# A change to a kernel

A Trainium2 kernel in raw Bass. Each change is traced through the code before it is run; then its result is given, and at the end why.

## The inputs

From the reference program:

~~~python
kernel_name = 'mk_dlrm_tower_d1_rec_r8_83f2f5'
~~~

The reference program's inputs, by name, type and shape:

~~~text
dense_ctx: float32 [1024, 16]
ids: int32 [1024, 39]
tbl_0: float32 [1000, 16]
tbl_1: float32 [12500, 16]
tbl_2: float32 [1250, 16]
tbl_3: float32 [125000, 16]
tbl_4: float32 [12500, 16]
tbl_5: float32 [1250, 16]
tbl_6: float32 [1250, 16]
tbl_7: float32 [125000, 16]
tbl_8: float32 [1000, 16]
tbl_9: float32 [1000, 16]
tbl_10: float32 [12500, 16]
tbl_11: float32 [1000, 16]
tbl_12: float32 [1250, 16]
tbl_13: float32 [1000, 16]
tbl_14: float32 [125000, 16]
tbl_15: float32 [1250, 16]
tbl_16: float32 [125000, 16]
tbl_17: float32 [125000, 16]
tbl_18: float32 [1250, 16]
tbl_19: float32 [125000, 16]
tbl_20: float32 [1250, 16]
tbl_21: float32 [1250, 16]
tbl_22: float32 [1250, 16]
tbl_23: float32 [12500, 16]
tbl_24: float32 [125000, 16]
tbl_25: float32 [125000, 16]
tbl_26: float32 [1250, 16]
tbl_27: float32 [1250, 16]
tbl_28: float32 [12500, 16]
tbl_29: float32 [12500, 16]
tbl_30: float32 [1000, 16]
tbl_31: float32 [125000, 16]
tbl_32: float32 [12500, 16]
tbl_33: float32 [1000, 16]
tbl_34: float32 [1250, 16]
tbl_35: float32 [12500, 16]
tbl_36: float32 [1250, 16]
tbl_37: float32 [1250, 16]
tbl_38: float32 [125000, 16]
W_top1: float32 [272, 512]
b_top1: float32 [512]
W_top2: float32 [512, 256]
b_top2: float32 [256]
W_top3: float32 [256, 1]
L0_rec_W0: float32 [1521, 128]
L0_rec_W1: float32 [2496, 128]
L0_rec_W2: float32 [2496, 128]
L0_rec_b0: float32 [128]
L0_rec_b1: float32 [128]
L0_rec_b2: float32 [128]
~~~

## The kernel

This version passes the check below.

~~~python
from contextlib import ExitStack
import concourse.bass as bass
from concourse import mybir
F32 = mybir.dt.float32
F32R = mybir.dt.float32r
I32 = mybir.dt.int32
U32 = mybir.dt.uint32
ALU = mybir.AluOpType
ACT = mybir.ActivationFunctionType
P = 128
B, F, D = 1024, 39, 16
L, H = 128, 64
DENSE = 16
COLS = B * D
CH = 512
QS = 4
BC = CH // D
FL = P // BC
GATHERS = -(-F // FL)
CHUNKS = COLS // CH
BLOCKS = CHUNKS // QS
SHIFTS = (F + 1) // 2
SPT = P // F
SPARE = P - SPT * F
SELF0 = F - SPARE
NEAR, FAR = 6, 13
LEFT = 64
T0 = -(-SHIFTS // SPT)
QUADS = 4
R = P // QUADS
TX = -(-F // QUADS)
T1 = 2 * TX
XROWS = F + SPT * T0 - 1
M1, M2 = 512, 256
NAT, DSPLIT, PSPLIT = range(3)
KINDS = "NSQ"
EARLY = 4
RING = (4, 2, 4)
class Job:
    def __init__(self, layer, t0, n, kind):
        self.layer, self.t0, self.n, self.kind = layer, t0, n, kind
        self.split = kind != NAT
        self.parts = LEFT if layer == 0 and t0 == T0 - 1 else P
        self.tx, self.turned = t0 % TX, t0 // TX
        assert layer == 0 or self.tx + n <= TX
JOBS = {0: "0N2 2S2 4N2 6N1",
        1: "0N2 2Q2 4N2 10S2 12Q2 14Q2 6S2 8N2 16S2 18Q2",
        2: "8N2 0Q2 2N2 4Q2 6N2 10S2 12Q2 14Q2 16S2 18Q2"}
FIRST = "0N2 2N2 4N2 6N1"
SHIFT_ENDS = (2, 4, 6, T0)
QUAD_ENDS = (4, 6, TX)
SELF_LOADS = SPT + 1
SHIFT_LOADS = (SPT + 1, SPT, SPT, 2)
QUAD_LOADS = (QUADS, QUADS, QUADS + 1)
QUAD_FIELDS = [list(range(0, 10)), list(range(10, 19)) + [9], list(range(19, 29)), list(range(29, 39))]
def layer_jobs(layer, jobs=None):
    jobs = [Job(layer, int(g[:-2]), int(g[-1]), KINDS.index(g[-2])) for g in (jobs or JOBS[layer]).split()]
    tiles = sorted(t for j in jobs for t in range(j.t0, j.t0 + j.n))
    assert tiles == list(range(T0 if layer == 0 else T1))
    return jobs
def spans(ends):
    return list(zip((0,) + ends[:-1], ends))
def plan():
    first, chunk = layer_jobs(0, FIRST), layer_jobs(1) + layer_jobs(0) + layer_jobs(2)
    per = []
    for kind in (NAT, DSPLIT, PSPLIT):
        n = 0
        for j in first:
            if j.kind == kind:
                j.n_before = n
                n += 1
        start = n
        for j in chunk:
            if j.kind == kind:
                j.n_before = n
                n += 1
        per.append(n - start)
        assert per[kind] * QS % RING[kind] == 0
    return first, chunk, per
def cin_tower(nc, ids, bases, table, dense_t, w_top1, b_top1, w_top2, b_top2, w_top3,
              w0a, w0b, w1, w2, b0, b1, b2, out):
    first_jobs, chunk_jobs, PER = plan()
    n1, n0 = len(layer_jobs(1)), len(layer_jobs(0))
    jobs1, jobs0, jobs2 = chunk_jobs[:n1], chunk_jobs[n1:n1 + n0], chunk_jobs[n1 + n0:]
    x_dram = nc.dram_tensor("x_rows", (CHUNKS, XROWS, CH), F32, kind="Internal").ap()
    with ExitStack() as ctx:
        def sb(name, shape, dt=F32):
            return ctx.enter_context(nc.sbuf_tensor(name, shape, dt))
        def pb(name):
            return ctx.enter_context(nc.psum_tensor(name, [P, CH], F32))
        def sem(name):
            return ctx.enter_context(nc.semaphore(name))
        bases_sb = sb("bases_sb", [P, GATHERS], I32)
        rows_all = sb("rows_all", [P, CHUNKS, GATHERS], I32)
        rows_now = [sb(f"rows_now{i}", [P, GATHERS], I32) for i in range(2)]
        emb = [sb(f"emb{i}", [P, GATHERS * D]) for i in range(QS)]
        x_self = sb("x_self", [P, CH])
        x_shift = sb("x_shift", [P, T0, CH])
        x_quad = [sb(f"x_quad{i}", [P, TX, CH]) for i in range(2)]
        kinds = (NAT, DSPLIT, PSPLIT)
        z_nat = [sb(f"z_nat{i}", [P, 2, CH]) for i in range(RING[NAT])]
        z_pool = [sb(f"z_pool{i}", [P, 2, CH]) for i in range(RING[PSPLIT])]
        z_hi, z_lo = [None] * 3, [None] * 3
        for k in (DSPLIT, PSPLIT):
            z_hi[k] = [sb(f"z_hi{k}_{i}", [P, 2, CH], F32R) for i in range(RING[k])]
            z_lo[k] = [sb(f"z_lo{k}_{i}", [P, 2, CH], F32R) for i in range(RING[k])]
        r01 = [sb(f"r01_{i}", [P, CH]) for i in range(2)]
        r2 = sb("r2", [P, CH])
        sum01 = sb("sum01", [P, BC + B])
        sum2 = sb("sum2", [P, BC + B])
        bias = [sb(f"bias{i}", [P, 1]) for i in range(3)]
        all_jobs = layer_jobs(0) + layer_jobs(1) + layer_jobs(2)
        split_jobs = [j for j in all_jobs if j.split]
        s_at, n_split = {}, 0
        for j in split_jobs:
            s_at[j.layer, j.t0] = n_split
            n_split += j.n
        W_AT = (0, T0, T0 + T1)
        w_all = sb("w_all", [P, T0 + 2 * T1, L])
        w_hi = sb("w_hi", [P, n_split, L], F32R)
        w_lo = sb("w_lo", [P, n_split, L], F32R)
        stage = x_quad[1][:].rearrange("p t (a l) -> p (t a) l", l=L)
        w0_a, w0_b = stage[:, 0:T0, :], stage[:, T0:2 * T0, :]
        def w_of(j):
            return w_all[0:j.parts, W_AT[j.layer] + j.t0:W_AT[j.layer] + j.t0 + j.n, :]
        def w_part(w, j):
            return w[0:j.parts, s_at[j.layer, j.t0]:s_at[j.layer, j.t0] + j.n, :]
        wt1 = x_shift[:, 0:3, :]
        wt2 = x_shift[:, 3:5, :].rearrange("p a (k n) -> p (a k) n", n=M2)
        y_sb = x_shift[0:1, 5:7, :].rearrange("p a n -> p (a n)")
        wt3 = x_self[:, 0:M2 // P]
        bt1 = x_self[:, 8:8 + M1 // P]
        bt2 = x_self[:, 16:16 + M2 // P]
        hid1 = [x_quad[0][:, s * 4:(s + 1) * 4, :] for s in range(2)]
        dense = [x_quad[0][g * R:g * R + DENSE, 8:10, :].rearrange("p t n -> p (t n)") for g in range(QUADS)]
        wt1_dense = [wt1[g * R:g * R + DENSE, 2, :] for g in range(QUADS)]
        hid2 = z_pool
        ps = [pb("ps_layer0"), pb("ps_layer1"), pb("ps_layer2")]
        h = [pb("h_straight"), pb("h_turned")]
        z_ps = ctx.enter_context(nc.psum_tensor("z_ps", [P, 2, CH], F32))
        self_ps = pb("self_ps")
        ps_m = [self_ps, ps[0], h[0], h[1]]
        ids_in = sem("ids_in")
        small_in = sem("small_in")
        w0_in = sem("w0_in")
        w_in = [sem("w1_in"), sem("w2_in")]
        w0_made = sem("w0_made")
        w_hi_made = sem("w_hi_made")
        w_split_made = sem("w_split_made")
        shift_cleared = sem("shift_cleared")
        rows_made = sem("rows_made")
        rows_copied = sem("rows_copied")
        emb_in = [sem(f"emb_in{i}") for i in range(QS)]
        x_stored = sem("x_stored")
        x_self_in = sem("x_self_in")
        x_shift_in = [sem(f"x_shift_in{g}") for g in range(len(SHIFT_ENDS))]
        self_made = sem("self_made")
        x_quad_in = [[sem(f"x_quad_in{i}_{g}") for g in range(len(QUAD_ENDS))] for i in range(2)]
        z_made = [sem(f"z_made{k}") for k in kinds]
        hi_made = [sem(f"hi_made{k}") for k in kinds]
        lo_made = [sem(f"lo_made{k}") for k in kinds]
        z_used = [sem(f"z_used{k}") for k in kinds]
        h_made = [sem("h1_made"), sem("h2_made")]
        ps0_free = sem("ps0_free")
        r01_made = sem("r01_made")
        r01_used = sem("r01_used")
        r2_made = sem("r2_made")
        r2_used = sem("r2_used")
        top_in = sem("top_in")
        ps_m_made = sem("ps_m_made")
        ps_m_read = sem("ps_m_read")
        out_stored = sem("out_stored")
        ps_free = [ps0_free, r01_made, r2_made]
        passed = {nc.sync: sem("sp_passed"), nc.scalar: sem("act_passed"), nc.gpsimd: sem("pool_passed"), nc.tensor: sem("pe_passed")}
        TOP = M1 // P + M2 // P + 1
        AHEAD = 2
        N_HIDDEN2 = 2 * (M1 // P)
        N_Y = N_HIDDEN2 + 2 * (M2 // P)
        WRAPS = -(-(XROWS - F) // GATHERS)
        X_STORE = 16 * (FL + WRAPS)
        def place(job, c):
            absent = job.layer == 2 and type(c) is int and c == CHUNKS - 1
            return job.n_before - absent * sum(j.kind == job.kind for j in jobs0)
        def count(job, c):
            return place(job, c) + 1 if c is None else c * PER[job.kind] + place(job, c) + 1
        def ring(job, c, q):
            return (place(job, c) + (0 if c is None else q * PER[job.kind])) % RING[job.kind]
        def wait_made(eng, job, c):
            wait_apart(eng, z_made[job.kind], count(job, c))
        def wait_used(eng, job, c):
            eng.wait_ge(z_used[job.kind], count(job, c) + RING[job.kind])
        def wait_apart(eng, s, value):
            eng.wait_ge(s, value)
            eng.sem_inc(passed[eng], 1)
        def blocks(eng, body):
            with eng.Fori(0, BLOCKS - 1) as i:
                body(i, False)
            body(BLOCKS - 1, True)
        def x_rows(row0, dims, c):
            (_, run) = dims[-1]
            return bass.AP(x_dram.tensor, c * (XROWS * CH) + row0 * CH,
                           [[s * CH, n] for s, n in dims[:-1]] + [[1, run * CH]])
        def z_of(job, c, q):
            if job.kind == DSPLIT:
                return z_ps[0:job.parts, 0:job.n, :]
            z = z_nat if job.kind == NAT else z_pool
            return z[ring(job, c, q)][0:job.parts, 0:job.n, :]
        def part(z, job, c, q):
            return z[job.kind][ring(job, c, q)][0:job.parts, 0:job.n, :]
        def top_bank(n):
            return ps_m[n % 2] if n < AHEAD else ps_m[(n - AHEAD) % 4]
        def x_tiles(j, q):
            return x_quad[q % 2][:, j.tx:j.tx + j.n, :]
        def store_rows(eng, c, slot, first, end, fields):
            for fl in fields:
                n = min(GATHERS, end - first - fl * GATHERS)
                dst = bass.AP(x_dram.tensor, c * (XROWS * CH) + (first + fl * GATHERS) * CH,
                              [[D, BC], [CH, n], [1, D]])
                eng.dma_start(dst, emb[slot][fl * BC:(fl + 1) * BC, 0:n * D].rearrange(
                    "b (m d) -> b m d", d=D)).then_inc(x_stored, 16)
        block = ctx.enter_context(nc.Block())
        @block.sync
        def _(sp):
            sp.dma_start(rows_all[:], ids).then_inc(ids_in, 16)
            sp.dma_start(bases_sb[:], bases).then_inc(ids_in, 16)
            sp.dma_start(w0_a, w0a).then_inc(w0_in, 16)
            sp.dma_start(w0_b, w0b).then_inc(w0_in, 16)
            for w, at, w_sem in ((w1, W_AT[1], w_in[0]), (w2, W_AT[2], w_in[1])):
                sp.dma_start(w_all[:, at:at + T1, :], w).then_inc(w_sem, 16)
            for i, b in enumerate((b0, b1, b2)):
                sp.dma_start(bias[i][:], b.rearrange("(p o) -> p o", o=1)).then_inc(small_in, 16)
            def emb_there(i, q):
                wait_apart(sp, emb_in[q % QS], 16 * GATHERS * (i + q // QS + 1))
            def store_x(c, q):
                store_rows(sp, c, q % QS, 0, F, range(FL))
                store_rows(sp, c, q % QS, F, XROWS, range(WRAPS))
            def load_self(c):
                for j in range(SPT):
                    rows = slice(j * F, (j + 1) * F)
                    sp.dma_start(x_self[rows], x_rows(0, [[1, F], [1, 1]], c)).then_inc(x_self_in, 16)
                sp.dma_start(x_self[SPT * F:P], x_rows(SELF0, [[1, SPARE], [1, 1]], c)).then_inc(x_self_in, 16)
            def load_shift(c, g):
                t, end = spans(SHIFT_ENDS)[g]
                if end == T0:
                    left = x_shift[:, T0 - 1, :]
                    sp.dma_start(left[0:F], x_rows(FAR, [[1, F], [1, 1]], c)).then_inc(x_shift_in[g], 16)
                    sp.dma_start(left[F:LEFT], x_rows(NEAR, [[1, LEFT - F], [1, 1]], c)).then_inc(x_shift_in[g], 16)
                    return
                for j in range(SPT):
                    rows = slice(j * F, (j + 1) * F)
                    sp.dma_start(x_shift[rows, t:end].rearrange("p t n -> p (t n)"),
                                 x_rows(j * T0 + t, [[1, F], [1, end - t]], c)).then_inc(x_shift_in[g], 16)
                if t == 0:
                    sp.dma_start(x_shift[SPT * F:P, 0:2, :],
                                 x_rows(SELF0 - NEAR, [[1, SPARE], [2 * NEAR, 2], [1, 1]], c)).then_inc(x_shift_in[g], 16)
            def load_quad(c, q, g):
                t, end = spans(QUAD_ENDS)[g]
                for k in range(QUADS):
                    rows, fields = slice(k * R, (k + 1) * R), QUAD_FIELDS[k][t:end]
                    n = len(fields) if fields[-1] > fields[0] else len(fields) - 1
                    sp.dma_start(x_quad[q % 2][rows, t:t + n].rearrange("p t n -> p (t n)"),
                                 x_rows(fields[0], [[0, R], [1, n]], c)).then_inc(x_quad_in[q % 2][g], 16)
                    if n < len(fields):
                        sp.dma_start(x_quad[q % 2][rows, end - 1], x_rows(fields[-1], [[0, R], [1, 1]], c)
                                     ).then_inc(x_quad_in[q % 2][g], 16)
            def load_top():
                for k in range(2):
                    sp.dma_start(wt1[:, k, :], w_top1[k * P:(k + 1) * P, :]).then_inc(top_in, 16)
                for g in range(QUADS):
                    sp.dma_start(wt1_dense[g], w_top1[2 * P:, :]).then_inc(top_in, 16)
                    sp.dma_start(dense[g], dense_t).then_inc(top_in, 16)
                sp.dma_start(wt2, w_top2.rearrange("(k p) n -> p k n", p=P)).then_inc(top_in, 16)
                sp.dma_start(wt3, w_top3).then_inc(top_in, 16)
                sp.dma_start(bt1, b_top1).then_inc(top_in, 16)
                sp.dma_start(bt2, b_top2).then_inc(top_in, 16)
            shift_parts, quad_parts = range(len(SHIFT_ENDS)), range(len(QUAD_ENDS))
            emb_there(0, 0)
            store_rows(sp, 0, 0, 0, F, (0, 1))
            store_rows(sp, 0, 0, F, XROWS, (0,))
            sp.wait_ge(x_stored, X_STORE)
            load_self(0)
            sp.wait_ge(shift_cleared, 1)
            for g in shift_parts:
                load_shift(0, g)
            for g in quad_parts:
                load_quad(0, 0, g)
            for j in first_jobs:
                wait_made(sp, j, None)
            sp.wait_ge(x_stored, X_STORE * 2)
            load_self(1)
            for g in shift_parts:
                load_shift(1, g)
            sp.wait_ge(w0_made, 1)
            for g in quad_parts:
                load_quad(1, 1, g)
            def body(i, last):
                for q in range(QS):
                    c = i * QS + q
                    if last and q == QS - 1:
                        load_top()
                        break
                    two_on = not (last and q == QS - 2)
                    if two_on:
                        emb_there(i, q + 2)
                        store_x(c + 2, q + 2)
                    for j in jobs0:
                        wait_made(sp, j, c)
                    if two_on:
                        wait_apart(sp, x_stored, X_STORE * (c + 3))
                        load_self(c + 2)
                        for g in shift_parts:
                            load_shift(c + 2, g)
                    for j in jobs2:
                        wait_made(sp, j, c)
                    if two_on:
                        for g in quad_parts:
                            load_quad(c + 2, q, g)
            blocks(sp, body)
            sp.wait_ge(ps_m_read, 2 * TOP)
            sp.dma_start(out.rearrange("b o -> o b"), y_sb).then_inc(out_stored, 16)
            sp.wait_ge(out_stored, 16)
        @block.gpsimd
        def _(pool):
            pool.sem_inc(lo_made[PSPLIT], RING[PSPLIT])
            pool.wait_ge(ids_in, 32)
            def add_bases(first, end):
                nc.gpsimd.tensor_tensor(
                    rows_all[:, first:end], rows_all[:, first:end],
                    bases_sb[:].rearrange("p (o m) -> p o m", o=1).broadcast_to([P, end - first, GATHERS]),
                    ALU.add).then_inc(rows_made, 1)
            def gather_rows(i, c, q):
                wait_apart(pool, x_stored, X_STORE * (c - 2))
                wait_apart(pool, emb_in[(q - 2) % QS], 16 * GATHERS * (i + (q - 2) // QS + 1))
                nc.gpsimd.tensor_copy(rows_now[q % 2][:], rows_all[:, bass.ds(c, 1), :].rearrange(
                    "p o m -> p (o m)")).then_inc(rows_copied, 1)
                wait_apart(pool, rows_copied, c - 2)
            def gather_piece(rows, slot, m):
                nc.gpsimd.indirect_dma_start(
                    out=emb[slot][:, m * D:(m + 1) * D], out_offset=None, in_=table,
                    in_offset=bass.IndirectOffsetOnAxis(ap=rows.bitcast(U32), axis=0),
                ).then_inc(emb_in[slot], 16)
            def gather(q, first, end):
                for m in range(first, end):
                    gather_piece(rows_now[q % 2][:, m:m + 1], q % QS, m)
            add_bases(0, 3)
            pool.wait_ge(rows_made, 1)
            for c in range(3):
                for m in range(GATHERS):
                    gather_piece(rows_all[:, c, m:m + 1], c, m)
                if c == 0:
                    add_bases(3, CHUNKS)
            pool.wait_ge(rows_made, 2)
            def split_lo(job, c, q):
                wait_apart(pool, hi_made[PSPLIT], count(job, c))
                nc.gpsimd.tensor_tensor(part(z_lo, job, c, q), z_of(job, c, q), part(z_hi, job, c, q).bitcast(F32),
                                        ALU.subtract).then_inc(lo_made[PSPLIT], 1)
            lo1 = [j for j in jobs1 if j.kind == PSPLIT]
            lo2 = [j for j in jobs2 if j.kind == PSPLIT]
            def body(i, last):
                for q in range(QS):
                    c = i * QS + q
                    more = not (last and q + 3 >= QS)
                    if more:
                        gather_rows(i, c + 3, q + 3)
                        gather(q + 3, 0, 1)
                    split_lo(lo1[0], c, q)
                    split_lo(lo1[1], c, q)
                    if more:
                        gather(q + 3, 1, 2)
                    split_lo(lo1[2], c, q)
                    if more:
                        gather(q + 3, 2, 5)
                    split_lo(lo1[3], c, q)
                    if more:
                        gather(q + 3, 5, GATHERS)
                    for j in lo2:
                        split_lo(j, c, q)
            blocks(pool, body)
        @block.scalar
        def _(act):
            for free in ps_free:
                act.sem_inc(free, 1)
            def round_w(layer):
                for j in split_jobs:
                    if j.layer == layer:
                        nc.scalar.activation(w_part(w_hi, j), w_of(j), ACT.Copy).then_inc(w_hi_made, 1)
            act.wait_ge(w0_made, 1)
            round_w(0)
            act.wait_ge(w_in[0], 16)
            round_w(1)
            act.wait_ge(emb_in[0], 16 * GATHERS)
            store_rows(nc.scalar, 0, 0, 0, F, (2, 3))
            store_rows(nc.scalar, 0, 0, F, XROWS, (1,))
            act.wait_ge(w_in[1], 16)
            round_w(2)
            act.wait_ge(small_in, 48)
            def split_hi(job, c, q):
                n, kind = count(job, c), job.kind
                act.wait_ge(z_made[kind], n)
                act.wait_ge(z_used[kind], n)
                nc.scalar.activation(part(z_hi, job, c, q), z_of(job, c, q), ACT.Copy).then_inc(hi_made[kind], 1)
            def copy_self(chunk):
                act.wait_ge(x_self_in, SELF_LOADS * 16 * (chunk + 1))
                nc.scalar.activation(self_ps[:], x_self[:], ACT.Copy).then_inc(self_made, 1)
            def relu_h(layer, last_job, c):
                wait_used(act, last_job, c)
                nc.scalar.activation(h[0][0:H, :], ps[layer][0:H, :], ACT.Relu, bias=bias[layer][0:H, :])
                nc.scalar.activation(h[0][H:P, :], ps[layer][0:H, :], ACT.Relu,
                                     bias=bias[layer][0:H, :]).then_inc(h_made[layer], 1)
            def relu_h_turned(layer):
                for k in range(QUADS):
                    g = slice((k + 1) % 2 * R, (k + 1) % 2 * R + R)
                    relu = nc.scalar.activation(h[1][k * R:(k + 1) * R, :], ps[layer][g, :], ACT.Relu,
                                                bias=bias[layer][g, :])
                relu.then_inc(h_made[layer], 1)
            def relu_direct0(c, q):
                act.wait_ge(r01_used, c + 1)
                nc.scalar.activation(r01[q % 2][0:H, :], ps[0][H:P, :], ACT.Relu,
                                     bias=bias[0][H:P, :]).then_inc(ps_free[0], 1)
            def relu_direct1(q):
                nc.scalar.activation(r01[q % 2][H:P, :], ps[1][H:P, :], ACT.Relu,
                                     bias=bias[1][H:P, :]).then_inc(r01_made, 1)
            def relu2(c):
                wait_used(act, jobs2[-1], c)
                act.wait_ge(r2_used, c + 1)
                nc.scalar.activation(r2[:], ps[2][:], ACT.Relu, bias=bias[2][:]).then_inc(r2_made, 1)
            def relu_top(n, to, bias_m, m):
                act.wait_ge(ps_m_made, n + 1)
                nc.scalar.activation(to, top_bank(n)[:], ACT.Relu, bias=bias_m[:, m:m + 1]).then_inc(ps_m_read, 1)
            splits1, splits0, splits2 = [[j for j in jobs if j.split] for jobs in (jobs1, jobs0, jobs2)]
            early = splits1[:EARLY]
            half2 = jobs2[len(jobs2) // 2 - 1]
            assert not half2.turned and all(j.turned for j in jobs2[len(jobs2) // 2:])
            copy_self(0)
            relu_h(0, first_jobs[-1], None)
            relu_h_turned(0)
            act.wait_ge(emb_in[1], 16 * GATHERS)
            store_rows(nc.scalar, 1, 1, 0, F, range(FL))
            store_rows(nc.scalar, 1, 1, F, XROWS, range(WRAPS))
            for j in early:
                split_hi(j, 0, 0)
            def body(i, last):
                for q in range(QS):
                    c = i * QS + q
                    end = last and q == QS - 1
                    split_hi(splits1[4], c, q)
                    if not end:
                        copy_self(c + 1)
                    relu_direct0(c, q)
                    for j in splits1[5:]:
                        split_hi(j, c, q)
                    if not end:
                        for j in splits0:
                            split_hi(j, c, q)
                    relu_h(1, jobs1[-1], c)
                    relu_h_turned(1)
                    split_hi(splits2[0], c, q)
                    relu_direct1(q)
                    if end:
                        act.wait_ge(top_in, 14 * 16)
                        for m in range(AHEAD):
                            relu_top(m, hid1[0][:, m, :], bt1, m)
                    for j in splits2[1:4]:
                        split_hi(j, c, q)
                    if not end:
                        act.wait_ge(z_made[half2.kind], count(half2, c))
                        relu_h(0, jobs0[-1], c)
                    for j in splits2[4:]:
                        split_hi(j, c, q)
                    if not end:
                        act.wait_ge(z_made[jobs2[-1].kind], count(jobs2[-1], c))
                        relu_h_turned(0)
                        for j in early[:3]:
                            split_hi(j, c + 1, q + 1)
                    relu2(c)
                    if not end:
                        for j in early[3:]:
                            split_hi(j, c + 1, q + 1)
            blocks(act, body)
            for n in range(AHEAD, N_HIDDEN2):
                half_b, m = n // (M1 // P), n % (M1 // P)
                relu_top(n, hid1[half_b][:, m, :], bt1, m)
            for n in range(N_HIDDEN2, N_Y):
                half_b, m = (n - N_HIDDEN2) // (M2 // P), (n - N_HIDDEN2) % (M2 // P)
                relu_top(n, hid2[half_b][:, m, :], bt2, m)
            for half_b in range(2):
                n = N_Y + half_b
                act.wait_ge(ps_m_made, n + 1)
                nc.scalar.activation(y_sb[:, half_b * CH:(half_b + 1) * CH], top_bank(n)[0:1, :],
                                     ACT.Copy).then_inc(ps_m_read, 1)
        @block.vector
        def _(dve):
            dve.sem_inc(lo_made[DSPLIT], 1)
            dve.sem_inc(r01_used, 1)
            nc.vector.memset(r2[:], 0.0)
            nc.vector.memset(r01[1][:], 0.0)
            nc.vector.memset(x_shift[P - R:P, 2:T0 - 1, :], 0.0).then_inc(shift_cleared, 1)
            dve.wait_ge(w0_in, 32)
            nc.vector.tensor_tensor(w_all[:, 0:T0, :], w0_a, w0_b, ALU.add).then_inc(w0_made, 1)
            def split_w_lo(jobs):
                for j in jobs:
                    dve.wait_ge(w_hi_made, split_jobs.index(j) + 1)
                    nc.vector.tensor_tensor(w_part(w_lo, j), w_of(j), w_part(w_hi, j).bitcast(F32),
                                            ALU.subtract).then_inc(w_split_made, 1)
            def product(job, c, q, x, h):
                if job.kind == NAT:
                    dve.wait_ge(z_used[NAT], count(job, c))
                elif job.kind == PSPLIT:
                    dve.wait_ge(lo_made[PSPLIT], count(job, c))
                else:
                    dve.wait_ge(lo_made[DSPLIT], count(job, c))
                nc.vector.tensor_tensor(z_of(job, c, q), x,
                                        h.rearrange("p (o n) -> p o n", o=1).broadcast_to([job.parts, job.n, CH]),
                                        ALU.mult).then_inc(z_made[job.kind], 1)
            def split_lo(job, c, q):
                dve.wait_ge(hi_made[DSPLIT], count(job, c))
                nc.vector.tensor_tensor(part(z_lo, job, c, q), z_of(job, c, q), part(z_hi, job, c, q).bitcast(F32),
                                        ALU.subtract).then_inc(lo_made[DSPLIT], 1)
            def layer(jobs, c, q, wait_for, ahead_of={}):
                pending = None
                for k, j in enumerate(jobs):
                    wait_for(j)
                    if k in ahead_of:
                        ahead_of[k]()
                    assert not (pending and j.kind == DSPLIT)
                    if j.layer == 0:
                        product(j, c, q, x_shift[0:j.parts, j.t0:j.t0 + j.n, :], self_ps[0:j.parts])
                    else:
                        product(j, c, q, x_tiles(j, q), h[j.turned][:])
                    if pending:
                        split_lo(pending, c, q)
                    pending = j if j.kind == DSPLIT else None
                assert not pending
            def sum_dims(total, r, made, made_before, used, c):
                dve.wait_ge(made, made_before)
                nc.vector.tensor_reduce(total[:, bass.ds(c * BC, BC)], r[:].rearrange("p (b d) -> p b d", d=D),
                                        mybir.AxisListType.X, ALU.add).then_inc(used, 1)
            def layer0(jobs, c, q, chunk, ahead_of={}):
                def wait_x(j):
                    if j is jobs[0]:
                        dve.wait_ge(self_made, chunk + 1)
                    for g, (t, end) in enumerate(spans(SHIFT_ENDS)):
                        if j.t0 == t:
                            dve.wait_ge(x_shift_in[g], SHIFT_LOADS[g] * 16 * (chunk + 1))
                layer(jobs, c, q, wait_x, ahead_of)
            split_w_lo(split_jobs)
            layer0(first_jobs, None, 0, 0)
            def body(i, last):
                for q in range(QS):
                    c = i * QS + q
                    def wait1(j):
                        if j.tx == 0:
                            dve.wait_ge(h_made[0], 2 * c + 1 + j.turned)
                        for g, (t, end) in enumerate(spans(QUAD_ENDS)):
                            if j.t0 == t:
                                dve.wait_ge(x_quad_in[q % 2][g], QUAD_LOADS[g] * 16 * (QS // 2 * i + q // 2 + 1))
                    def wait2(j):
                        if j is jobs2[0] or j is jobs2[len(jobs2) // 2]:
                            dve.wait_ge(h_made[1], 2 * c + 1 + j.turned)
                    def sum2_before():
                        sum_dims(sum2, r2, r2_made, c + 1, r2_used, c)
                    def sum01_before():
                        sum_dims(sum01, r01[(q + 1) % 2], r01_made, c + 1, r01_used, c)
                    layer(jobs1, c, q, wait1, {7: sum2_before})
                    if not (last and q == QS - 1):
                        layer0(jobs0, c, q, c + 1, {2: sum01_before})
                    else:
                        sum01_before()
                    layer(jobs2, c, q, wait2)
            blocks(dve, body)
            sum_dims(sum01, r01[(CHUNKS + 1) % 2], r01_made, CHUNKS + 1, r01_used, CHUNKS)
            sum_dims(sum2, r2, r2_made, CHUNKS + 1, r2_used, CHUNKS)
        @block.tensor
        def _(pe):
            for k in kinds:
                pe.sem_inc(z_used[k], RING[k])
            def contract(jobs, c, q, bank, free=None, opens=True, closes=True):
                if opens:
                    pe.wait_ge(ps_free[bank], free)
                for j in jobs:
                    n, rows = count(j, c), j.parts
                    k = ring(j, c, q)
                    def tile(w, at, v, t, first=False, last=False):
                        return nc.tensor.matmul(ps[bank][:], w[0:rows, at + t, :], v[0:rows, t, :],
                                                start=opens and first and j is jobs[0] and t == 0,
                                                stop=closes and last and j is jobs[-1] and t == j.n - 1)
                    if j.split:
                        s, hi, lo = s_at[j.layer, j.t0], z_hi[j.kind][k], z_lo[j.kind][k]
                        pe.wait_ge(hi_made[j.kind], n)
                        for t in range(j.n):
                            tile(w_hi, s, hi, t, first=True)
                            tile(w_lo, s, hi, t)
                        pe.wait_ge(lo_made[j.kind], n + (RING[PSPLIT] if j.kind == PSPLIT else 1))
                        for t in range(j.n):
                            mm = tile(w_hi, s, lo, t, last=True)
                    else:
                        pe.wait_ge(z_made[NAT], n)
                        for t in range(j.n):
                            mm = tile(w_all, W_AT[j.layer] + j.t0, z_nat[k], t, first=True, last=True)
                    mm.then_inc(z_used[j.kind], 1)
            def contract_side_by_side(left, j, c, q):
                assert left.kind == j.kind == NAT and j.n == 2 and j.tx + j.n == TX and not j.turned
                z_left, z, w2_at = z_nat[ring(left, c, q)], z_nat[ring(j, c, q)], W_AT[2] + j.t0
                pe.wait_ge(z_made[NAT], count(left, c))
                pe.wait_ge(ps_free[2], c + 1)
                pe.wait_ge(z_made[NAT], count(j, c))
                nc.tensor.matmul(ps[0][:], w_all[0:LEFT, left.t0, :], z_left[0:LEFT, 0, :], start=False, stop=True)
                nc.tensor.matmul(ps[2][:], w_all[LEFT:P, w2_at + 1, :], z[LEFT:P, 1, :], start=True, stop=False)
                nc.tensor.matmul(ps[2][:], w_all[:, w2_at, :], z[:, 0, :], start=False, stop=False
                                 ).then_inc(z_used[NAT], 2)
            pe.wait_ge(w0_made, 1)
            contract(first_jobs, None, 0, 0, 1)
            for w_sem in w_in:
                pe.wait_ge(w_sem, 16)
            pe.wait_ge(w_split_made, len(split_jobs))
            def top(n, terms, first=True, last=True):
                if first and AHEAD <= n < AHEAD + 2:
                    pe.wait_ge(ps_m_read, n - 1)
                elif first and n >= AHEAD + 4:
                    pe.wait_ge(ps_m_read, n - 3)
                for k, (w, v) in enumerate(terms):
                    mm = nc.tensor.matmul(top_bank(n)[0:w.shape[-1], :], w, v, start=first and k == 0,
                                          stop=last and k == len(terms) - 1)
                if last:
                    mm.then_inc(ps_m_made, 1)
            def from_dense(half_b, m, g):
                return [(wt1_dense[g][:, m * P:(m + 1) * P], dense[g][:, half_b * CH:(half_b + 1) * CH])]
            def maps01(half_b, m):
                return [(wt1[:, 0, m * P:(m + 1) * P], sum01[:, BC + half_b * CH:BC + (half_b + 1) * CH])]
            def maps2(half_b, m):
                return [(wt1[:, 1, m * P:(m + 1) * P], sum2[:, BC + half_b * CH:BC + (half_b + 1) * CH])]
            def dense1(groups):
                for n in groups:
                    top(n, from_dense(n // (M1 // P), n % (M1 // P), n % (M1 // P)), last=False)
            def sums1(n):
                half_b, m = n // (M1 // P), n % (M1 // P)
                top(n, maps01(half_b, m) + maps2(half_b, m), first=False)
            def hidden2(half_b):
                pe.wait_ge(ps_m_read, (half_b + 1) * (M1 // P))
                for m in range(M2 // P):
                    top(N_HIDDEN2 + half_b * (M2 // P) + m,
                        [(wt2[:, k, m * P:(m + 1) * P], hid1[half_b][:, k, :]) for k in range(M1 // P)])
            def y(half_b):
                pe.wait_ge(ps_m_read, N_HIDDEN2 + (half_b + 1) * (M2 // P))
                top(N_Y + half_b, [(wt3[:, k:k + 1], hid2[half_b][:, k, :]) for k in range(M2 // P)])
            def body(i, last):
                for q in range(QS):
                    c = i * QS + q
                    contract(jobs1, c, q, 1, c + 1)
                    if not (last and q == QS - 1):
                        contract(jobs0[:-1], c, q, 0, c + 2, closes=False)
                        contract_side_by_side(jobs0[-1], jobs2[0], c, q)
                        contract(jobs2[1:], c, q, 2, opens=False)
                    else:
                        pe.wait_ge(top_in, 14 * 16)
                        pe.wait_ge(r2_used, CHUNKS // 2 + 2)
                        pe.wait_ge(r01_used, CHUNKS // 2 + 2)
                        pe.wait_ge(ps0_free, CHUNKS + 1)
                        dense1(range(AHEAD))
                        for n in range(AHEAD):
                            sums1(n)
                        contract(jobs2, c, q, 2, c + 1)
            blocks(pe, body)
            dense1(range(AHEAD, AHEAD + 4))
            for n in range(AHEAD, M1 // P):
                sums1(n)
            pe.wait_ge(r01_used, CHUNKS + 2)
            pe.wait_ge(r2_used, CHUNKS + 1)
            for n in range(M1 // P, AHEAD + 4):
                sums1(n)
            dense1(range(AHEAD + 4, N_HIDDEN2))
            for n in range(AHEAD + 4, N_HIDDEN2):
                sums1(n)
            hidden2(0)
            hidden2(1)
            y(0)
            y(1)
def pair_rows():
    import numpy as np
    a = np.full((T0, P), -1)
    b = np.full((T0, P), -1)
    seen = set()
    def put(t, row, f, g):
        if (min(f, g), max(f, g)) not in seen:
            seen.add((min(f, g), max(f, g)))
            a[t, row] = f * F + g
            if f != g:
                b[t, row] = g * F + f
    for t in range(T0 - 1):
        for j in range(SPT):
            for f in range(F):
                put(t, j * F + f, f, (f + j * T0 + t) % F)
    for f in range(F):
        put(T0 - 1, f, f, (f + FAR) % F)
    for f in range(LEFT - F):
        put(T0 - 1, F + f, f, f + NEAR)
    for i in range(SPARE):
        put(0, SPT * F + i, SELF0 + i, SELF0 + i - NEAR)
        put(1, SPT * F + i, SELF0 + i, (SELF0 + i + NEAR) % F)
    assert len(seen) == F * (F + 1) // 2
    return a, b
def kernel(**inputs):
    import numpy as np
    import concourse.bacc as bacc
    from concourse.bass_utils import run_bass_kernel_spmd
    nc = bacc.Bacc("TRN2", target_bir_lowering=False, num_devices=1)
    arrays = {}
    def give(name, a):
        a = np.ascontiguousarray(a)
        arrays[name] = a
        return nc.dram_tensor(name, a.shape, mybir.dt.from_np(a.dtype), kind="ExternalInput").ap()
    w0 = np.asarray(inputs["L0_rec_W0"])
    w0 = np.concatenate([w0, np.zeros((1, L), w0.dtype)])
    pairs = [w0[rows].transpose(1, 0, 2) for rows in pair_rows()]
    def by_quads(w):
        w = w.reshape(F, H // R, R, L)
        out = np.zeros((2, QUADS, TX, R, L), w.dtype)
        for turned in range(2):
            for k, fields in enumerate(QUAD_FIELDS):
                out[turned, k] = w[fields, (k + turned) % 2]
        out[0, 0:2, TX - 1] = 0
        return out.transpose(1, 3, 0, 2, 4).reshape(P, T1, L)
    tables = [np.asarray(inputs[f"tbl_{f}"]) for f in range(F)]
    ids = np.asarray(inputs["ids"])
    spare = FL * GATHERS - F
    ids = np.concatenate([ids, np.zeros((B, spare), ids.dtype)], axis=1)
    ids = ids.reshape(CHUNKS, BC, FL, GATHERS).transpose(2, 1, 0, 3).reshape(P, CHUNKS, GATHERS)
    first = np.array([sum(t.shape[0] for t in tables[:f]) for f in range(F)] + [0] * spare, ids.dtype)
    first = np.broadcast_to(first.reshape(FL, 1, GATHERS), (FL, BC, GATHERS)).reshape(P, GATHERS)
    args = [
        give("ids", ids),
        give("bases", first),
        give("table", np.concatenate(tables)),
        give("dense_t", np.asarray(inputs["dense_ctx"]).T),
        give("w_top1", np.asarray(inputs["W_top1"])),
        give("b_top1", np.asarray(inputs["b_top1"]).reshape(M1 // P, P).T),
        give("w_top2", np.asarray(inputs["W_top2"])),
        give("b_top2", np.asarray(inputs["b_top2"]).reshape(M2 // P, P).T),
        give("w_top3", np.asarray(inputs["W_top3"]).reshape(M2 // P, P).T),
        give("w0a", pairs[0]),
        give("w0b", pairs[1]),
        give("w1", by_quads(np.asarray(inputs["L0_rec_W1"]))),
        give("w2", by_quads(np.asarray(inputs["L0_rec_W2"]))),
        give("b0", np.asarray(inputs["L0_rec_b0"])),
        give("b1", np.asarray(inputs["L0_rec_b1"])),
        give("b2", np.asarray(inputs["L0_rec_b2"])),
    ]
    out = nc.dram_tensor("y", (B, 1), F32, kind="ExternalOutput").ap()
    cin_tower(nc, *args, out)
    r = run_bass_kernel_spmd(nc, [arrays], core_ids=[0])
    return r.results[0]["y"]
~~~

## The check

Each version is built for the chip and then run in the instruction-level simulator with its race detector on. The run must end, and the outputs must be finite and agree with the reference within bounds. A version can fail by a data race, a semaphore race, a deadlock, NaN or inf, wrong values, a read of memory that it has not written, or a refusal by the build. The simulator fills memory that was never written with NaN and refuses most reads of bytes that still belong to an earlier tile. The race detector takes semaphore waits and drains, with what follows from them, as order. Queue order serves between TensorE's matmuls and transposes, except in the row-tile case below; on another engine it does not order a compute instruction's write after an earlier compute instruction's read, whatever the distance. It also counts as data races, when nothing orders them, two engines on one PSUM bank and 32-partition quadrant, reads included; two matmuls from different row tiles of one tiling mode into one bank and quadrant; and two Pool instructions in which different Q7 cores both read or both write the same 16 partitions, the cores being counted from each operand's start partition. A wait on an engine's compute instruction covers its earlier compute instructions. Most reads of SBUF or PSUM bytes last written under another tensor's name are refused, padding included.

## Change 1, to the kernel above

~~~diff
--- before.py
+++ after.py
@@ -135,6 +135,9 @@
         dense = [x_quad[0][g * R:g * R + DENSE, 8:10, :].rearrange("p t n -> p (t n)") for g in range(QUADS)]
         wt1_dense = [wt1[g * R:g * R + DENSE, 2, :] for g in range(QUADS)]
         hid2 = z_pool
+        wt2_hi, wt2_lo = [z[DSPLIT][0][:].rearrange("p a n -> p (a n)").rearrange("p (k n) -> p k n", n=M2)
+                          for z in (z_hi, z_lo)]
+        hid1_hi, hid1_lo = z_hi[PSPLIT], z_lo[PSPLIT]
         ps = [pb("ps_layer0"), pb("ps_layer1"), pb("ps_layer2")]
         h = [pb("h_straight"), pb("h_turned")]
         z_ps = ctx.enter_context(nc.psum_tensor("z_ps", [P, 2, CH], F32))
@@ -169,6 +172,8 @@
         top_in = sem("top_in")
         ps_m_made = sem("ps_m_made")
         ps_m_read = sem("ps_m_read")
+        top_hi_made = sem("top_hi_made")
+        top_lo_made = sem("top_lo_made")
         out_stored = sem("out_stored")
         ps_free = [ps0_free, r01_made, r2_made]
         passed = {nc.sync: sem("sp_passed"), nc.scalar: sem("act_passed"), nc.gpsimd: sem("pool_passed"), nc.tensor: sem("pe_passed")}
@@ -218,6 +223,11 @@
                               [[D, BC], [CH, n], [1, D]])
                 eng.dma_start(dst, emb[slot][fl * BC:(fl + 1) * BC, 0:n * D].rearrange(
                     "b (m d) -> b m d", d=D)).then_inc(x_stored, 16)
+        def load_self(eng, c):
+            for j in range(SPT):
+                rows = slice(j * F, (j + 1) * F)
+                eng.dma_start(x_self[rows], x_rows(0, [[1, F], [1, 1]], c)).then_inc(x_self_in, 16)
+            eng.dma_start(x_self[SPT * F:P], x_rows(SELF0, [[1, SPARE], [1, 1]], c)).then_inc(x_self_in, 16)
         block = ctx.enter_context(nc.Block())
         @block.sync
         def _(sp):
@@ -234,11 +244,6 @@
             def store_x(c, q):
                 store_rows(sp, c, q % QS, 0, F, range(FL))
                 store_rows(sp, c, q % QS, F, XROWS, range(WRAPS))
-            def load_self(c):
-                for j in range(SPT):
-                    rows = slice(j * F, (j + 1) * F)
-                    sp.dma_start(x_self[rows], x_rows(0, [[1, F], [1, 1]], c)).then_inc(x_self_in, 16)
-                sp.dma_start(x_self[SPT * F:P], x_rows(SELF0, [[1, SPARE], [1, 1]], c)).then_inc(x_self_in, 16)
             def load_shift(c, g):
                 t, end = spans(SHIFT_ENDS)[g]
                 if end == T0:
@@ -278,7 +283,6 @@
             store_rows(sp, 0, 0, 0, F, (0, 1))
             store_rows(sp, 0, 0, F, XROWS, (0,))
             sp.wait_ge(x_stored, X_STORE)
-            load_self(0)
             sp.wait_ge(shift_cleared, 1)
             for g in shift_parts:
                 load_shift(0, g)
@@ -287,7 +291,7 @@
             for j in first_jobs:
                 wait_made(sp, j, None)
             sp.wait_ge(x_stored, X_STORE * 2)
-            load_self(1)
+            load_self(sp, 1)
             for g in shift_parts:
                 load_shift(1, g)
             sp.wait_ge(w0_made, 1)
@@ -307,7 +311,7 @@
                         wait_made(sp, j, c)
                     if two_on:
                         wait_apart(sp, x_stored, X_STORE * (c + 3))
-                        load_self(c + 2)
+                        load_self(sp, c + 2)
                         for g in shift_parts:
                             load_shift(c + 2, g)
                     for j in jobs2:
@@ -391,6 +395,8 @@
             act.wait_ge(emb_in[0], 16 * GATHERS)
             store_rows(nc.scalar, 0, 0, 0, F, (2, 3))
             store_rows(nc.scalar, 0, 0, F, XROWS, (1,))
+            act.wait_ge(x_stored, X_STORE)
+            load_self(nc.scalar, 0)
             act.wait_ge(w_in[1], 16)
             round_w(2)
             act.wait_ge(small_in, 48)
@@ -477,9 +483,15 @@
                         for j in early[3:]:
                             split_hi(j, c + 1, q + 1)
             blocks(act, body)
-            for n in range(AHEAD, N_HIDDEN2):
+            act.wait_ge(z_used[DSPLIT], (CHUNKS - 1) * PER[DSPLIT] + sum(j.kind == DSPLIT for j in jobs1 + jobs2) + RING[DSPLIT])
+            nc.scalar.activation(wt2_hi, wt2, ACT.Copy).then_inc(top_hi_made, 1)
+            for n in range(0, N_HIDDEN2, 2):
                 half_b, m = n // (M1 // P), n % (M1 // P)
-                relu_top(n, hid1[half_b][:, m, :], bt1, m)
+                if n >= AHEAD:
+                    relu_top(n, hid1[half_b][:, m, :], bt1, m)
+                    relu_top(n + 1, hid1[half_b][:, m + 1, :], bt1, m + 1)
+                act.wait_ge(ps_m_read, n + 2)
+                nc.scalar.activation(hid1_hi[n // 2][:], hid1[half_b][:, m:m + 2, :], ACT.Copy).then_inc(top_hi_made, 1)
             for n in range(N_HIDDEN2, N_Y):
                 half_b, m = (n - N_HIDDEN2) // (M2 // P), (n - N_HIDDEN2) % (M2 // P)
                 relu_top(n, hid2[half_b][:, m, :], bt2, m)
@@ -570,6 +582,13 @@
             blocks(dve, body)
             sum_dims(sum01, r01[(CHUNKS + 1) % 2], r01_made, CHUNKS + 1, r01_used, CHUNKS)
             sum_dims(sum2, r2, r2_made, CHUNKS + 1, r2_used, CHUNKS)
+            dve.wait_ge(top_hi_made, 1)
+            nc.vector.tensor_tensor(wt2_lo, wt2, wt2_hi.bitcast(F32), ALU.subtract).then_inc(top_lo_made, 1)
+            for n in range(0, N_HIDDEN2, 2):
+                half_b, m = n // (M1 // P), n % (M1 // P)
+                dve.wait_ge(top_hi_made, n // 2 + 2)
+                nc.vector.tensor_tensor(hid1_lo[n // 2][:], hid1[half_b][:, m:m + 2, :], hid1_hi[n // 2][:].bitcast(F32),
+                                        ALU.subtract).then_inc(top_lo_made, 1)
         @block.tensor
         def _(pe):
             for k in kinds:
@@ -636,10 +655,15 @@
                 half_b, m = n // (M1 // P), n % (M1 // P)
                 top(n, maps01(half_b, m) + maps2(half_b, m), first=False)
             def hidden2(half_b):
-                pe.wait_ge(ps_m_read, (half_b + 1) * (M1 // P))
+                pairs = M1 // P // 2
+                pe.wait_ge(top_lo_made, 1 + (half_b + 1) * pairs)
                 for m in range(M2 // P):
-                    top(N_HIDDEN2 + half_b * (M2 // P) + m,
-                        [(wt2[:, k, m * P:(m + 1) * P], hid1[half_b][:, k, :]) for k in range(M1 // P)])
+                    terms = []
+                    for k in range(M1 // P):
+                        w_hi_k, w_lo_k = [w[:, k, m * P:(m + 1) * P] for w in (wt2_hi, wt2_lo)]
+                        hi, lo = [v[half_b * pairs + k // 2][:, k % 2, :] for v in (hid1_hi, hid1_lo)]
+                        terms += [(w_hi_k, hi), (w_lo_k, hi), (w_hi_k, lo)]
+                    top(N_HIDDEN2 + half_b * (M2 // P) + m, terms)
             def y(half_b):
                 pe.wait_ge(ps_m_read, N_HIDDEN2 + (half_b + 1) * (M2 // P))
                 top(N_Y + half_b, [(wt3[:, k:k + 1], hid2[half_b][:, k, :]) for k in range(M2 // P)])
~~~

### Trace

1. The diff, in order.
 - New views: `wt2_hi`, `wt2_lo` over `z_hi[DSPLIT][0]`, `z_lo[DSPLIT][0]`; `hid1_hi`, `hid1_lo` are the four-slot lists `z_hi[PSPLIT]`, `z_lo[PSPLIT]`.
 - New semaphores `top_hi_made`, `top_lo_made`.
 - `load_self` takes an engine; chunk 0's call goes from SP to ACT behind `act.wait_ge(x_stored, X_STORE)`; other calls pass `sp`.
 - ACT tail: a z_used wait, a rounding of `wt2`, relus in pairs, each followed by a rounding of `hid1`.
 - DVE tail: five subtractions.
 - PE `hidden2`: three F32R terms per k, waiting on `top_lo_made`.

2. Constants. CHUNKS = 16384/512 = 32, BC = 32, FL = 4, GATHERS = 10, T0 = 7, XROWS = 59, WRAPS = 2, X_STORE = 16*6 = 96, M1//P = 4, M2//P = 2, N_HIDDEN2 = 8, N_Y = 12, TOP = 7. PER[DSPLIT] = 3 (jobs1) + 1 (jobs0) + 2 (jobs2) = 6.

3. Shapes. `z_hi[DSPLIT][0]` is [128,2,512], flattened to 1024, then [128,4,256]. `wt2` is `x_shift[:, 3:5, :]` viewed as [128,4,256]; these agree. `hid1[half_b][:, m:m + 2, :]` is [128,2,512], the shape of a z slot. For n = 0, 2, 4, 6 the pair (half_b, m) is (0,0), (0,2), (1,0), (1,2) and the slot n//2 is 0..3, within RING[PSPLIT] = 4. PE picks `half_b * 2 + k // 2` and `k % 2`, which names the same data.

4. Operand rules. F32R outputs come from an ACT Copy and a DVE subtract, as `w_hi` and `w_lo` do. Both matmul operands are F32R in all three term kinds. The stationary slice is [128,128], the moving one [128,512], the output one 2 KiB bank in fp32. All DVE inputs start at partition 0, so the quadrant warning about two SBUF inputs does not apply. No SBUF is added.

5. The moved load: can ACT's wait be met by the wrong increments? Chunk 0's stores are SP's `(0, 1)` and wrap 0, and ACT's `(2, 3)` and wrap 1: six DMAs, 96. Chunk 1's stores sit on ACT after `relu_h_turned(0)`, later in the same program. Chunk 2's are in SP's body, after the `first_jobs` waits. So 96 means all six landed, which matches the Trainium skill's DMA page: only the full count means data has landed.

6. Is SP's own wait on 96 still safe? ACT's chunk 1 stores follow `relu_h(0, first_jobs[-1], None)`, which needs PE, which needs DVE products behind `x_shift_in`. Those loads are issued after SP's wait. The order does not rest on the removed line.

7. Could the load to `x_self` from ACT clash with SP's `load_self(sp, 1)`? SP first waits `wait_made(sp, j, None)`; DVE's first product waits `self_made` 1; `copy_self(0)` waits `x_self_in` 4*16 = 64. Those 64 can come only from ACT's four DMAs, since SP's next four are behind that chain. Neither a write clash nor a mixed count remains. `copy_self(1)` waits 128.

8. Does the move make a cycle? ACT waits for SP's three stores; SP waits only for `emb_in[0]`, which Pool's gathers provide. DVE stays in `split_w_lo` until `round_w(2)`, which follows on ACT, but DVE has already signalled `shift_cleared` and `w0_made`. SP's `load_shift(0, g)` needs nothing from ACT beyond its stores. It proceeds.

9. `wt2_hi` overwrite. The ACT wait is 31*6 + 5 + 2 = 193. PE's increments: initial 2, 31 chunks of 6, then 3 + 2 in the last chunk without jobs0: 193. Reachable, and it is the last one. PE's z_used comes after `lo_made`, so DVE's `split_lo` read of `z_hi` is also finished. `wt2` was loaded: ACT waited `top_in` 14*16, and load_top posts 2 + 8 + 4 = 14.

10. `hid1_hi` overwrite has no PSPLIT wait in the new lines, and the last job of layer 2 is `18Q2`, after `16S2`. Is the last PSPLIT read by PE open? ACT's `relu2(31)` ran earlier with `wait_used(act, jobs2[-1], c)`, and jobs2[-1] is `18Q2`; it waits z_used[PSPLIT] at count + 4. With c the int 31, the `absent` term subtracts jobs0's PSPLIT jobs, of which there are none. That covers all earlier PE reads of every slot, and Pool's reads of `z_hi` through `lo_made`. Closed by the wait in `relu2`.

11. `hid1_lo` and `wt2_lo` on DVE. DVE waits `top_hi_made`, which ACT raises after steps 9 and 10, so PE's reads and Pool's writes of `z_lo[PSPLIT]` precede. DVE's read of `wt2` inherits `top_in` through ACT.

12. ACT reading its own relu output. `act.wait_ge(ps_m_read, n + 2)`: each relu_top adds one, relu n+1 makes n+2. For n = 0 both relus ran in the last body trip; for n = 2 the value is 4; for n = 6 it is 8. The read after write is ordered by a semaphore. DVE for n = 6 waits `top_hi_made` 5: wt2 is 1, the four pairs bring 5.

13. PE. `hidden2(0)` waits 1 + 2 = 3: wt2_lo and pairs 0, 1. `hidden2(1)` waits 5, the total. The removed wait on `ps_m_read` also guarded banks: `top(8)` still waits ps_m_read ≥ 5, bank (8-2)%4 = 2, last read by relu 4; 9, 10, 11 wait 6, 7, 8. The guard survives inside `top`.

14. Progress at the tail. PE's dense1 over 2..5 needs reads 1 and 2, done in the body. ACT's relu 2, 3 need `sums1(2)`, `sums1(3)`, which come before the `r01_used` wait. DVE's last sums precede its `top_hi_made` wait, so `sums1(4)` on goes ahead. dense1(6), (7) need reads 3, 4. All of sums1 up to 7 precedes `hidden2`, so ACT reaches relu 7, DVE reaches 5, PE continues. `y` waits 10 and 12; SP waits 14 = 12 relus + 2 copies.

15. Values. hi*hi, lo*hi and hi*lo are summed and only lo*lo is dropped, the form the kernel's layers use. The first term carries start, the last carries stop; no other group is open in that bank.

16. Weighing: no fault found. The riskiest access is ACT's write into `z_hi[PSPLIT]` without its own wait, closed by `wait_used(act, jobs2[-1], c)` in `relu2`; next is the `x_self` load on ACT, closed by `x_self_in` and `self_made`. The forecast is that the version should pass.

Verdict before the run: it passes the check (chance of passing: 90 in 100).

### Result

The version passed the check. It also gave the right result on a Trainium2 chip.

## Why change 1 passed

A near version failed with a data race:

~~~text
RaceCondition: Single-core race (core 0)
READ(x_quad0) without proper synchronization with prior op WRITE(x_quad0) which is Activation instruction #1024, but this READ is only synchronized with Activation instructions through #1020.
Prior Instruction I-2531 : ACT Activation wait:S[ps_m_made]>=3 out=[dt.float32@x_quad0_set+1024:[[5120, 128], [1, 512]]] in=[dt.float32@self_ps_set:[[512, 128], [1, 512]], dt.float32@x_self_set+10:[[512, 128], [1, 1]], 1, 0] func=ActivationFunctionType.Relu  update:S[ps_m_read]++1
[cut]
~~~

From that version to this one:

~~~diff
--- before.py
+++ after.py
@@ -491,4 +491,5 @@
                     relu_top(n, hid1[half_b][:, m, :], bt1, m)
                     relu_top(n + 1, hid1[half_b][:, m + 1, :], bt1, m + 1)
+                act.wait_ge(ps_m_read, n + 2)
                 nc.scalar.activation(hid1_hi[n // 2][:], hid1[half_b][:, m:m + 2, :], ACT.Copy).then_inc(top_hi_made, 1)
             for n in range(N_HIDDEN2, N_Y):
~~~

The weakest place is ACT reading back its own output. Two `relu_top` calls write one [128, 512] slice of `hid1` each, in `x_quad[0]`, and the next ACT instruction, the Copy into `hid1_hi[n // 2][:]`, reads both. ACT's FIFO queue gives issue order, not completion. What keeps it right is `act.wait_ge(ps_m_read, n + 2)`: relu n + 1 raises `ps_m_read` to n + 2 on completion. The values are 2, 4, 6 and 8.

The near version lacks exactly that line. Its message names as earlier write an ACT Relu waiting `ps_m_made` >= 3, at offset 1024 with bias at `x_self` + 10. That is n = 2, m = 2 (2 × 512 = 1024, bias column 8 + 2). The reader is not named; it is likely the Copy for n = 2, since the only other read of that slice, DVE's subtraction, waits for the `top_hi_made` that this Copy raises. The read is ordered only through Activation instruction #1020 and the write is #1024.

The deciding rule comes from the task's check, which takes waits and drains as order, and from the message. The VectorE page supports it on the chip: without a semaphore, a ScalarE accumulator output was read stale as the next op's scale. A relu tile read back at once is not measured there. The present version passed the check and gave the right result on the chip; no chip run of the near version is shown.

The trace in hindsight. The forecast was right. Step 12 decided it: "The read after write is ordered by a semaphore", with values 2, 4 and 8, and the omitted n = 4 needs 6. The near version shows the race when that wait is missing. Step 16 ranked the `z_hi[PSPLIT]` overwrite as riskiest; it is closed by `wait_used(act, jobs2[-1], c)` as stated. The recounts hold: 193 for `z_used`, 96 for `x_stored`, 64 for `x_self_in`, 5 for `top_hi_made`, 14 for `ps_m_read`. The pass settles the moved `x_self` load and the reuse of the split buffers for the checker, and the chip's right result agrees.

To carry over. When a change makes an engine read a tile that the same engine has just written, look for a wait from which the write's completion follows (here on the writer's own completion semaphore) or an explicit drain, and check a wait's count against the last write covered.
